# A change to a kernel

A Trainium2 kernel in Tile. Each change is traced through the code before it is run; then its result is given, and at the end why.

## The inputs

The reference program's inputs, by name, type and shape:

~~~text
x: float32 [16, 64, 256]
ctx_768: float32 [16, 1024, 192]
L0_xattn_Wq: float32 [256, 256]
L0_xattn_bq: float32 [256]
L0_xattn_Wk: float32 [256, 192]
L0_xattn_bk: float32 [256]
L0_xattn_Wv: float32 [256, 192]
L0_xattn_bv: float32 [256]
L0_attn_w_qkv: float32 [256, 768]
L0_attn_ln_w: float32 [256]
L0_attn_w_proj: float32 [256, 256]
L0_ffn_gate_w: float32 [8, 256]
L0_ffn_w1: float32 [8, 256, 704]
L0_ffn_w2: float32 [8, 704, 256]
L0_ffn_w3: float32 [8, 256, 704]
L0_ffn_sw1: float32 [256, 384]
L0_ffn_sw2: float32 [384, 256]
L0_ffn_sw3: float32 [256, 384]
L1_xattn_Wq: float32 [256, 256]
L1_xattn_bq: float32 [256]
L1_xattn_Wkv: float32 [512, 192]
L1_xattn_bkv: float32 [512]
L1_xattn_Wo: float32 [256, 256]
L1_xattn_bo: float32 [256]
L1_attn_attention_mask: int32 [4, 512]
L1_attn_ln_attn_g: float32 [256]
L1_attn_ln_attn_b: float32 [256]
L1_attn_Wq: float32 [256, 256]
L1_attn_bq: float32 [256]
L1_attn_Wk: float32 [256, 256]
L1_attn_bk: float32 [256]
L1_attn_Wv: float32 [256, 256]
L1_attn_bv: float32 [256]
L1_attn_ln_conv_g: float32 [256]
L1_attn_ln_conv_b: float32 [256]
L1_attn_conv_w: float32 [256, 64, 4]
L1_attn_conv_b: float32 [256]
L1_attn_ln_boom_g: float32 [256]
L1_attn_ln_boom_b: float32 [256]
L1_attn_Wb: float32 [1024, 256]
L1_attn_bb: float32 [1024]
L1_attn_Wu: float32 [256, 1024]
L1_attn_bu: float32 [256]
L1_ffn_router_W: float32 [256, 8]
L1_ffn_router_b: float32 [8]
L1_ffn_W1: float32 [8, 256, 1024]
L1_ffn_b1: float32 [8, 1024]
L1_ffn_W2: float32 [8, 1024, 256]
L1_ffn_b2: float32 [8, 256]
L2_xattn_Wq: float32 [256, 512]
L2_xattn_Wk: float32 [192, 512]
L2_xattn_Wv: float32 [192, 512]
L2_xattn_Wo: float32 [512, 256]
L2_xattn_bo: float32 [256]
L2_attn_theta_log: float32 [128]
L2_attn_nu_log: float32 [128]
L2_attn_gamma_log: float32 [128]
L2_attn_B_re: float32 [128, 256]
L2_attn_B_im: float32 [128, 256]
L2_attn_C_re: float32 [256, 128]
L2_attn_C_im: float32 [256, 128]
L2_attn_D: float32 [256]
L2_ffn_Wg: float32 [256, 8]
L2_ffn_bg: float32 [8]
L2_ffn_W1: float32 [8, 256, 1024]
L2_ffn_W2: float32 [8, 256, 1024]
L2_ffn_W3: float32 [8, 1024, 256]
L3_xattn_Wq: float32 [256, 512]
L3_xattn_Wk: float32 [192, 512]
L3_xattn_Wv: float32 [192, 512]
L3_xattn_Wo: float32 [512, 256]
L3_xattn_bo: float32 [256]
L3_attn_in_proj_w: float32 [256, 1024]
L3_attn_conv_w: float32 [512, 1, 3]
L3_attn_conv_b: float32 [512]
L3_attn_x_proj_w: float32 [512, 544]
L3_attn_dt_proj_w: float32 [512, 512]
L3_attn_dt_proj_b: float32 [512]
L3_attn_out_proj_w: float32 [512, 256]
L3_attn_A_log: float32 [512, 16]
L3_attn_D_param: float32 [512]
L3_ffn_k0: bool [512, 1024]
L3_ffn_k1: bool [1024, 1024]
L3_ffn_k2: bool [1024, 256]
L3_ffn_s0: float32 []
L3_ffn_s1: float32 []
L3_ffn_s2: float32 []
~~~

## The kernel

This version passes the check below. Parts that the changes do not touch are left out, as marked.

~~~python
from contextlib import ExitStack, nullcontext
from types import SimpleNamespace
import numpy as np
import concourse.bass as bass
import concourse.tile as tile
from concourse import mybir
from concourse.masks import make_causal_mask, make_identity, make_upper_triangular
F32 = mybir.dt.float32
I32 = mybir.dt.int32
U8 = mybir.dt.uint8
AF = mybir.ActivationFunctionType
ALU = mybir.AluOpType
AX = mybir.AxisListType
PSUM = bass.MemoryType.PSUM
B, S, D = 16, 64, 256
T = B * S
NT = T // 128
KEYS, CD = 1024, 192
HC = CD // 2
NK = KEYS // 128
E = 8
# ... lines 22 to 32 left out
CHUNK = 256
NC = T // CHUNK
class Net:
# ... lines 36 to 70 left out
        at = VEC_AT[name] + n
# ... lines 72 to 76 left out
    def pack(self, ahead=True):
        k = self.at
        self.at += 1
        self.start_pack(k)
        if ahead:
            self.start_pack(k + 1)
        return self.loaded.pop(k)
# ... lines 84 to 86 left out
    def carve(self, rows, *shape):
        n = int(np.prod(shape))
        v = self.ring_tile[:rows, self.ring_at : self.ring_at + n]
        self.ring_at += n
        assert self.ring_at <= RING
        if len(shape) == 2:
            v = v.rearrange("p (a b) -> p a b", b=shape[1])
        elif len(shape) == 3:
            v = v.rearrange("p (a b c) -> p a b c", b=shape[1], c=shape[2])
        return v
    def load(self, name, n=None):
        src = self.a[name] if n is None else self.a[name][n]
        w = self.carve(*src.shape)
        self.nc.sync.dma_start(w, src)
        return w
    def load_row(self, name):
        src = self.a[name]
        w = self.carve(1, src.shape[-1])
        self.nc.sync.dma_start(w, src)
        return w
    def load_ctx_weights(self, name, row):
        w = self.carve(HC + 1, 2, self.a[name].shape[-1])
# ... lines 109 to 147 left out
    def more_ctx(self, pool):
        for _ in range(2):
            n = len(self.ctx)
            cT = pool.tile([128, 2, KEYS], F32, name=f"ctxT{n}")
            self.nc.gpsimd.memset(cT[HC : HC + 1, 1, :], 1.0)
            ck = pool.tile([128, NK, CD], F32, name=f"ctx{n}")
            self.ctxT.append(cT)
            self.ctx.append(ck)
    def fetch_ctx(self, b, tokens=True):
        nc = self.nc
        n = self.ctx_n % len(self.ctx)
        self.ctx_n += 1
        cT, ck = self.ctxT[n], self.ctx[n]
        nc.sync.dma_start(
            cT[:HC], self.a["ctxT"][b].rearrange("(c p) k -> p c k", p=HC)
        )
        if tokens:
            nc.sync.dma_start(ck, self.a["ctx"][b])
        return cT, ck
# ... lines 167 to 170 left out
        self.nc.vector.tensor_reduce(nmx, sc, AX.X, ALU.max, negate=True)
        p = self.lp.tile([128, KEYS], F32, tag="p", bufs=2, name="p")
        self.nc.scalar.activation(p, sc, AF.Exp, bias=nmx, accum_out=sums)
        return p
    def keys_first(self, p, between=lambda: None):
        pT = self.lp.tile([128, NK, 128], F32, tag="pT", bufs=self.n_pT, name="pT")
        for g in range(2):
            ps = self.room_t([128, 4, 128])
            for u in range(4):
                at = (g * 4 + u) * 128
                self.nc.tensor.transpose(ps[:, u, :], p[:, at : at + 128], self.ident)
            if g or self.spare_dve:
                self.nc.scalar.copy(pT[:, 4 * g : 4 * g + 4, :], ps)
            else:
                self.nc.vector.tensor_copy(pT[:, 0:4, :], ps)
            if not g:
                between()
        return pT
    def averages(self, o, sums):
        r = self.small.tile([128, 1], F32, name="av_r")
        self.nc.vector.reciprocal(r, sums)
        on = self.lp.tile([128, CD + 1], F32, tag="on", bufs=2, name="on")
        self.nc.gpsimd.memset(on[:, CD:], 1.0)
        self.nc.vector.tensor_scalar(on[:, :CD], o, r, None, ALU.mult)
        return on
    def staggered(self, first, second, items):
        held = None
        for x in items:
            got = (x, first(x))
            if held is not None:
                second(*held)
            held = got
        second(*held)
    def pack_L0_first(self):
        self.slot()
# ... lines 206 to 221 stand in the diff
        self.spare_dve = True
        self.tag, self.tag_bufs = "t", 2
        self.hid_tag, self.hid_bufs = "pT", self.n_pT
        self.more_ctx(self.lp)
        self.norm_x()
        hT = self.hT
        def fetch(i):
            got = [self.fetch_ctx(2 * i + par, tokens=False) for par in range(2)]
            for par, (_, ck) in enumerate(got):
                nc.sync.dma_start(ck, self.a["ctx"][2 * i + par])
            return got
        with self.tc.manual_schedule(engines={mybir.EngineType.PE}):
            qT = self.act.tile([128, 2, T], F32, tag="htok", name="qT")
            for half in range(2):
                cols = bass.ts(half, 512)
                for o in range(2):
                    ps = self.misc([128, 512])
                    self.mm(ps, [(wq[:, c, o * 128 : (o + 1) * 128], hT[:, c, cols]) for c in range(2)])
                    nc.vector.tensor_scalar(
                        qT[:, o, cols], ps, self.col("L0x_bq", o), D**-0.5, ALU.add, ALU.mult
                    )
            qp = self.lp.tile([HC + 1, 2, T], F32, name="qp")
            for half in range(2):
                cols = bass.ts(half, 512)
                for ch in range(2):
                    rows = HC + ch
                    ps = self.misc([rows, 512])
                    self.mm(ps, [(wk[:, o, ch * HC : ch * HC + rows], qT[:, o, cols]) for o in range(2)])
                    self.evict(qp[:rows, ch, cols], ps)
            ctxs = {i: fetch(i) for i in range(2)}
            wqkv, wproj = self.load("L0a_wqkv"), self.load("L0a_wproj")
            attn = self.causal_attention(wqkv, wproj)
            def scores(i):
                ctx = ctxs.pop(i) if i in ctxs else fetch(i)
                if i == 2:
                    self.gate_w = self.load("L0f_gateT")
                    self.shared = tuple(self.load(f"L0f_{n}") for n in ("sw1", "sw3", "sw2"))
                sc = self.lps.tile([128, KEYS], F32, tag="sc", bufs=2, name="sc")
                for kh in range(2):
                    keys = bass.ts(kh, 512)
                    for ch in range(2):
                        for par in range(2):
                            b = 2 * i + par
                            nc.tensor.matmul(
                                sc[64 * par : 64 * par + 64, keys], qp[: HC + ch, ch, b * S : (b + 1) * S],
                                ctx[par][0][: HC + ch, ch, keys], start=ch == 0, stop=ch == 1,
                            )
                    if not kh:
                        attn.go()
                sums = self.one_sum()
                return ctx, sums, self.exp_rows(sc, sums)
            def averaged(i, ctx, sums, pT):
                o = self.misc([128, CD])
                for t in range(NK):
                    for par in range(2):
                        nc.tensor.matmul(
# ... lines 278 to 285 stand in the diff
                nc.tensor.transpose(ps[:HC, 0, :], on[:, :HC], self.ident)
                nc.tensor.transpose(ps[: HC + 1, 1, :], on[:, HC:], self.ident)
                onT = self.lp.tile([HC + 1, 2, 128], F32, tag="onT", bufs=2, name="onT")
                nc.vector.tensor_copy(onT[:HC, 0, :], ps[:HC, 0, :])
                nc.scalar.copy(onT[: HC + 1, 1, :], ps[: HC + 1, 1, :])
                return onT
            def output(i, onT):
                po = self.misc([128, D])
                self.mm(po, [(onT[: HC + ch, ch, :], wv[: HC + ch, ch, :]) for ch in range(2)])
                self.add_to_x(i, po)
# ... lines 296 to 309 stand in the diff
                attn.go()
# ... lines 311 to 319 stand in the diff
                    while k == 2 and attn.turned < NC:
                        yield
                    yield from self.shared_part(k)
            shared = parts()
            while attn.go():
                next(shared, None)
            for _ in shared:
                pass
        self.spare_dve, self.sb = False, None
    def pack_heads64(self, l):
        self.slot()
        wq, wkT, wv, wo = (self.load(f"{l}x_{n}") for n in ("Wq", "WkT", "Wv", "Wo"))
        bo = self.carve(128, D)
        self.nc.sync.dma_start(bo, self.a[f"{l}x_bo"][0].partition_broadcast(128))
        wv0, wv1 = (v.rearrange("p (n d) -> p n d", d=64) for v in (wv[:, :512], wv[:, 512:]))
        rooms = self.carve(40, 4, 128), self.carve(128, 4, 128), self.carve(128, 4, 128)
        return wq, wkT, wv0, wv1, wo, bo, rooms, (self.carve(128, 4, D), self.carve(128, 8, 64))
    def fetch_cut_ctx(self, b, tokens=True):
        nc = self.nc
        n = self.ctx_n % len(self.ctx)
        self.ctx_n += 1
        cT = self.ctxT[n].rearrange("p c k -> p (c k)")
        ck = self.ctx[n]
        src = self.a["ctxT"][b]
        nc.sync.dma_start(cT[:, :KEYS], src[:128])
        for kh in range(2):
            nc.sync.dma_start(cT[64 * kh : 64 * kh + 64, KEYS : KEYS + 512], src[128:, bass.ts(kh, 512)])
        if tokens:
            nc.sync.dma_start(ck, self.a["ctx"][b])
        return cT, ck
    def heads64(
        self, large=None, breathe=lambda place: None, finished=lambda i: None, first=lambda: None
    ):
        nc = self.nc
        wq, wkT, wv0, wv1, wo, bo, (sels, rb, vT), self.spent = self.pack()
        large = large or self.misc
        qpT, hT = {}, {}
        nc.gpsimd.iota(
            sels.rearrange("p h (r d) -> p h r d", r=2), pattern=[[1, 4], [32, 2], [0, 64]], base=0,
# ... lines 359 to 374 left out
        def queries(i):
# ... lines 376 to 382 left out
            qpT[i] = qT, [
                [self.lp.tile([128, 8, S], F32, tag=f"qp{n}", bufs=3, name=f"qp{n}") for _ in range(2)]
                for n in range(2)
            ]
        def with_keys(i, n):
            qT, qp = qpT[i]
            ps = [large([128, 4, 2, S]) for _ in range(2)]
# ... lines 390 to 401 left out
        def scores(i, par, g, sums, ctx, between):
            qp = qpT[i][1]
            sc = [self.lps.tile([128, KEYS], F32, tag="sc", bufs=2, name="sc") for _ in range(2)]
            for n in range(2):
                if n and between is not None:
                    with_keys(*between)
                for u in range(2):
                    h = 4 * g + 2 * u
                    for kh in range(2):
                        rows = slice(64 * kh, 64 * kh + 64) if n else slice(0, 128)
                        at = slice(KEYS, KEYS + 512) if n else bass.ts(kh, 512)
                        nc.tensor.matmul(
                            sc[u][:, bass.ts(kh, 512)],
                            qp[n][par][rows, h : h + 2, :].rearrange("p h q -> p (h q)"), ctx[0][rows, at],
# ... lines 416 to 431 left out
        def averages(x, pT, ck, onT):
# ... lines 433 to 438 left out
            for t in range(NK):
                for r in range(2):
                    cols = slice(64 * r, 64 * r + 64)
                    nc.tensor.matmul(
                        o2[cols, :].rearrange("p (u q) -> p u q", u=2), ck[:, t, 128:], pT[:, t, :, cols],
                        start=t == 0, stop=t == NK - 1,
                    )
            for t in range(NK):
                nc.tensor.matmul(
                    o, ck[:, t, :128], pT[:, t].rearrange("p u q -> p (u q)"), start=t == 0, stop=t == NK - 1
# ... lines 449 to 469 left out
        def values(onT):
            ps = [self.misc([128, 2, 128]) for _ in range(2)]
# ... lines 472 to 490 left out
        with self.tc.manual_schedule(engines={mybir.EngineType.PE}):
# ... lines 492 to 499 left out
            for k in range(len(steps) + 2):
                now = due = None
                if k < len(steps):
# ... lines 503 to 509 left out
                    if not g:
                        ctx = self.fetch_cut_ctx(2 * i + par)
                    now = {"x": x, "ctx": ctx, "onT": onT, "sums": sums}
                due, tile = tile, None
                breathe(0)
                if one is not None:
                    pT = self.lp.tile([128, NK, 2, 128], F32, tag="pT", bufs=1, name="pT")
# ... lines 517 to 525 left out
                if now is not None:
                    between = (i + 1, g) if par and i + 1 < NT else None
                    now["p"] = scores(*x, sums, ctx, between)
                breathe(3)
                if due is not None:
                    values(due["onT"])
                if one is not None:
                    averages(one["x"], pT, one["ctx"][1], one["onT"])
                if due is not None:
                    output(due["x"][0])
                    finished(due["x"][0])
                if one is not None and one["x"][1:] == (1, 1):
                    tile = one
                if now is not None and (par, g) == (0, 1):
                    if i + 2 < NT:
                        normalized(i + 2)
                    if i + 1 < NT:
                        queries(i + 1)
                one = now
    def pair_masks(self, pool=None):
        nc = self.nc
        pool = pool or self.lp
        of = pool.tile([8, 2, 128], I32, name="of")
        nc.gpsimd.iota(of, pattern=[[128, 2], [1, 128]], base=0, channel_multiplier=0)
        nc.vector.tensor_scalar(of, of, 4, None, ALU.logical_shift_right)
        mine = pool.tile([8, 2], F32, name="mine")
        sel = pool.tile([8, 2, 2, 128], F32, name="sel")
        head = sel[:, 1]
        nc.vector.tensor_copy(head, of)
        for h in range(2):
            nc.vector.tensor_scalar(mine[:, h : h + 1], self.lane[:8], 2.0, float(h), ALU.mult, ALU.add)
            nc.vector.tensor_scalar(sel[:, h], head, mine[:, h : h + 1], None, ALU.is_equal)
        own = pool.tile([128, 2], F32, name="own")
        nc.vector.tensor_scalar(own, self.pair4, 4.0, None, ALU.mult)
# ... lines 560 to 568 stand in the diff
                lw[:, c, :], self.pair4, self.col("L0a_lnw", c), self.col("L0a_lnw", c), ALU.mult, ALU.mult
            )
        sel, own = self.pair_masks(sb)
        self.routed = self.route_setup(2)
        def normalized(i, o):
            x = self.xs[:, i, :]
            mv, rs = self.norm_tile(x, 1e-5)
# ... lines 576 to 584 stand in the diff
            yield
            hT = sb.tile([128, 2, 128], F32, tag="hTs", bufs=3, name="hTs")
            self.evict(hT, self.transposed(o))
            yield
            yield
            ps = self.misc([128, 2, D])
            self.mm(ps.rearrange("p a b -> p (a b)"), [(hT[:, c, :], wqkv[:, c, :512]) for c in range(2)])
            sq = sb.tile([128, D], F32, tag="sq", bufs=3, name="sq")
            ss = self.small.tile([128, 2], F32, name="ss")
            for j in range(2):
                nc.scalar.activation(sq, ps[:, j, :], AF.Square, accum_out=ss[:, j : j + 1])
            nc.vector.tensor_scalar(ss, ss, 1.0 / D, 1e-6, ALU.mult, ALU.add)
            rr = self.small.tile([128, 2], F32, name="rr")
            nc.gpsimd.tensor_tensor(rr, ss, self.nhalf.to_broadcast([128, 2]), ALU.pow)
            nc.vector.tensor_tensor(qk, ps, rr.unsqueeze(2).to_broadcast([128, 2, D]), ALU.mult)
            pv = self.misc([128, D])
            self.mm(pv, [(hT[:, c, :], wqkv[:, c, 512:]) for c in range(2)])
            nc.scalar.copy(v, pv)
            for _ in range(3):
                yield
            pt = self.lps.tile([128, 2, 2, 128], F32, tag="t", bufs=2, name="pt")
            for j in range(2):
                for c in range(2):
                    nc.tensor.transpose(pt[:, j, c, :], qk[:, j, c * 128 : (c + 1) * 128], self.ident)
            for c in range(2):
                nc.vector.tensor_tensor(
                    qs[:, c], pt[:, 0, c, :].rearrange("p (b s) -> p b s", s=S).unsqueeze(2).to_broadcast([128, 2, 2, S]),
                    lw[:, c, :].unsqueeze(1).unsqueeze(3).to_broadcast([128, 2, 2, S]), ALU.mult,
                )
            nc.scalar.copy(kT, pt[:, 1])
            yield
            yield
            sc = [self.lps.tile([128, 2, 512], F32, tag="sc", bufs=2, name="sc") for _ in range(2)]
            for c in range(2):
                for b in range(2):
                    for j in range(4):
                        rows = slice(32 * j, 32 * j + 32)
                        at = (2 * c + b) * S
                        self.mm(
                            sc[j // 2][:, j % 2, at : at + S],
                            [(qs[rows, c, b].rearrange("p h q -> p (h q)"), kT[rows, c, b * S : (b + 1) * S])],
                        )
            sums = sb.tile([128, 2, 8], F32, tag="sums", bufs=3, name="sums")
            for jp in range(2):
# ... lines 629 to 637 left out
                nc.scalar.activation(p16[:, jp], sm, AF.Exp)
                nc.vector.tensor_reduce(sums[:, jp], p16[:, jp], AX.X, ALU.add)
            for _ in range(3):
                yield
            for jp in range(2):
                ps = self.lps.tile([128, 4, 128], F32, tag="t", bufs=2, name="pt")
                for n in range(4):
                    nc.tensor.transpose(
                        ps[:, n, :], p16[:, jp, 2 * n : 2 * n + 2].rearrange("p b k -> p (b k)"), self.ident
                    )
                self.evict(p16T[jp], ps)
# ... lines 649 to 651 left out
                r.rearrange("p b (c j) -> p j c b", j=4), sums.rearrange("p jp (u c b) -> p (jp u) c b", c=2, b=2)
            )
            yield
            pr = self.misc([8, 2, 128])
            for b in range(2):
                nc.tensor.transpose(pr[:, b, :], r[:, b, :], self.ident)
            rT = sb.tile([8, 2, 128], F32, tag="rT", bufs=3, name="rT")
            nc.scalar.copy(rT, pr)
            o = self.lps.tile([128, 2, 512], F32, tag="sc", bufs=2, name="o")
            for c in range(2):
                for par in range(2):
                    rows = slice(64 * par, 64 * par + 64)
                    for j in range(4):
                        n = 4 * c + j
                        nc.tensor.matmul(
                            o[32 * j : 32 * j + 32, par, c * 128 : c * 128 + 128],
                            v[rows, 32 * n : 32 * n + 32], p16T[j // 2][rows, 2 * (j % 2) + c, :], start=True, stop=True,
                        )
            o = o[:, :, : 4 * S].rearrange("p r (c n) -> p r c n", c=2)
            ym = sb.tile([128, 2, 2, S], F32, tag="ym", bufs=3, name="ym")
            nc.vector.tensor_scalar(ym, o[:, :, :, :S], own[:, 0:1], None, ALU.mult)
            for par in range(2):
                nc.vector.scalar_tensor_tensor(
                    ym[:, par], o[:, par, :, S:], own[:, 1:2], ym[:, par], ALU.mult, ALU.add
                )
            yield
            ps = self.misc([128, 2, 2, S])
            for c in range(2):
                self.mm(ps[:, c], [(sel[:, h, c, :], rT[:, :, 64 * h : 64 * h + 64]) for h in range(2)])
            yT = sb.tile([128, 2, 2, S], F32, tag="yT", bufs=3, name="yT")
            nc.vector.tensor_tensor(
                yT.rearrange("p c r q -> p r c q"), ym, ps.rearrange("p c r q -> p r c q"), ALU.mult
            )
            yield
            yield
# ... lines 687 to 692 stand in the diff
        def routing(g):
            if not g:
                self.htok = self.act.tile([128, NT, D], F32, tag="htok", name="htok")
                self.hT = self.act.tile([128, 2, T], F32, tag="hT", name="hT")
            for t in range(2):
                i = 2 * g + t
                normalized(i, self.htok[:, i, :])
                self.keep_row(i)
            for _ in range(2):
                yield
            for t in range(2):
                i = 2 * g + t
                cols = slice(i * 128, (i + 1) * 128)
                self.evict(self.hT[:, :, cols], self.transposed(self.htok[:, i, :]))
                yield
            ps = self.misc([128, 2, E])
            for t in range(2):
                cols = slice((2 * g + t) * 128, (2 * g + t + 1) * 128)
                self.mm(ps[:, t, :], [(self.hT[:, c, cols], self.gate_w[:, c, :]) for c in range(2)])
            s.turned = g + 1
            for _ in self.route(self.routed, ps, 2 * g):
# ... lines 714 to 722 stand in the diff
            if s.behind and next(s.behind[0], s) is s:
                s.behind.pop(0)
            return s.work or s.next < NT or s.behind
        s.go = go
        return s
    def pack_L1_xattn(self):
        self.slot()
        return tuple(self.load(f"L1x_{n}") for n in ("WqT", "K", "V", "Wo")) + (self.load_row("L1x_bo"),)
    def L1_xattn(self):
        nc = self.nc
        wq, wk, wv, wo, bo = self.pack()
        sel, own = self.pair_masks()
        sels = [self.lp.tile([40, 2, 128], F32, name=f"sels{n}") for n in range(2)]
        rTs = [self.lp.tile([40, 2, S], F32, name=f"rT{n}") for n in range(2)]
        for t in sels + rTs:
            nc.gpsimd.memset(t, 0.0)
        for h in range(2):
            nc.sync.dma_start(sels[0][32 * h : 32 * h + 8], sel[:, h])
            for half in range(2):
                at = 64 * half
                nc.sync.dma_start(sels[1][32 * h : 32 * h + 8, :, at : at + 64], sel[:, h, :, 64 - at : 128 - at])
        bias = self.lp.tile([128, D], F32, name="bias")
        def biases():
            bv = self.lp.tile([128, 2, 128], F32, name="bv")
            for c in range(2):
                nc.vector.tensor_scalar(bv[:, c, :], self.ones, self.col("L1x_bv", c), None, ALU.mult)
            ps = self.misc([128, D])
            self.mm(ps, [(bv[:, c, :], wo[:, c, :]) for c in range(2)] + [(self.ones[:1, :], bo)])
            nc.scalar.copy(bias, ps)
        qs = {}
        def queries(i):
            self.carry(i)
            mv, rs = self.norm_tile(self.xs[:, i, :], 1e-5)
            o = self.lp.tile([128, D], F32, tag="o", bufs=2, name="o")
            nc.vector.tensor_scalar(o, self.xs[:, i, :], mv[:, 0:1], rs, ALU.subtract, ALU.mult)
# ... lines 758 to 765 left out
            qs[i] = [self.lp.tile([128, 2, 2, 2, S], F32, tag=f"qs{n}", bufs=3, name=f"qs{n}") for n in range(2)]
            for m in range(2):
                for h in range(2):
                    nc.vector.tensor_scalar(
                        qs[i][0][:, m, :, h, :], ps[:, m, :].rearrange("p (b s) -> p b s", s=S),
                        self.col("L1x_bq", m), self.pair4[:, h : h + 1], ALU.add, ALU.mult,
                    )
            for r in range(2):
                nc.sync.dma_start(qs[i][1][64 * r : 64 * r + 64], qs[i][0][64 - 64 * r : 128 - 64 * r])
            yield
        kv = {}
        def keys_values(b):
            cT, _ = self.fetch_cut_ctx(b, tokens=False)
            kT = self.lp.tile([128, 2, KEYS], F32, tag="kT", bufs=2, name="kT")
            v = self.lp.tile([128, NK, D], F32, tag="v", bufs=2, name="v")
            kv[b] = kT, v
            def half(kh):
                return slice(64 * kh, 64 * kh + 64)
            def keys(o):
                cols = slice(o * 128, (o + 1) * 128)
                ps = [self.misc([128, 512]) for _ in range(2)]
                for kh in range(2):
                    nc.tensor.matmul(ps[kh], wk[:, kh, cols], cT[:, bass.ts(kh, 512)], start=True, stop=False)
                for kh in range(2):
                    nc.tensor.matmul(
                        ps[kh], wk[half(kh), 2, cols], cT[half(kh), KEYS : KEYS + 512], start=False, stop=True
                    )
                nc.vector.tensor_scalar(kT[:, o, :512], ps[0], self.col("L1x_bk", o), None, ALU.add)
                nc.scalar.activation(kT[:, o, 512:], ps[1], AF.Identity, bias=self.col("L1x_bk2", o))
            def values(s):
                ps = [self.misc([128, 2, D]) for _ in range(2)]
                for u in range(2):
                    at = (2 * s + u) * 128
                    for kh in range(2):
                        nc.tensor.matmul(
                            ps[kh][:, u, :], cT[:, 512 * kh + at : 512 * kh + at + 128], wv[:, 0, :],
                            start=u == 0, stop=False,
                        )
                for u in range(2):
                    at = (2 * s + u) * 128
                    for kh in range(2):
                        nc.tensor.matmul(
                            ps[kh][:, u, :], cT[half(kh), KEYS + at : KEYS + at + 128], wv[half(kh), 1, :],
                            start=False, stop=u == 1,
                        )
                for kh in range(2):
                    self.evict(v[:, 4 * kh + 2 * s : 4 * kh + 2 * s + 2, :], ps[kh])
            return [lambda: keys(0), lambda: values(0), lambda: keys(1), lambda: values(1)]
        def scores(b, g, sums):
            kT = kv[b][0]
            sc = [self.lps.tile([128, KEYS], F32, tag="sc", bufs=2, name="sc") for _ in range(2)]
            c = g // 2
            for kh in range(2):
                at = bass.ts(kh, 512)
                for u in range(2):
                    j = (2 * g + u + 2 * kh) % 4
                    rows = slice(32 * j, 32 * j + 32)
                    self.mm(
                        sc[u][:, at],
                        [(qs[b // 2][kh][rows, c, b % 2].rearrange("p h q -> p (h q)"), kT[rows, c, at])],
                    )
            return [self.exp_rows(sc[u], sums[:, 2 * g + u : 2 * g + u + 1]) for u in range(2)]
        def averages(b, g, pT, o):
            v = kv[b][1]
            for t in range(NK):
                for u in range(2):
                    n = 2 * g + u
                    j = (n + 2 * t) % 4
                    nc.tensor.matmul(
                        o[32 * j : 32 * j + 32, t % 2, n // 4, :], v[:, t, 32 * n : 32 * n + 32], pT[u][:, t, :],
                        start=t < 2, stop=t >= NK - 2,
# ... lines 837 to 861 left out
        with self.tc.manual_schedule(engines={mybir.EngineType.PE, mybir.EngineType.DVE}):
            biases()
            for piece, turn in zip(keys_values(0), (None, *[queries(0)] * 3)):
                piece()
                if turn is not None:
                    next(turn)
        with self.tc.manual_schedule(engines={mybir.EngineType.PE}):
            held, work = None, {}
            one, two = queries(1), queries(2)
            ahead = (one,), (one, two), (one, two), (two,)
            steps = [(b, g) for b in range(B) for g in range(4)]
            for k in range(len(steps) + 4):
                now, pT = None, []
                if held is not None:
                    hb, hg, p, hs = held
                    for u in range(2):
                        pT.append(self.keys_first(p[u]))
                if k < len(steps):
# ... lines 880 to 883 left out
                    if not k:
                        more.pop(0)()
                    now = (b, g, scores(b, g, sums), sums)
                for piece in work.pop((k, "early"), ()):
                    piece()
                if k < len(steps):
                    if more:
                        more.pop(0)()
                    if not b:
                        for turn in ahead[g]:
                            next(turn)
                    elif b % 2 == 0 and g < 3 and b // 2 + 2 < NT:
                        if not g:
                            ahead = queries(b // 2 + 2)
                        next(ahead)
# ... lines 899 to 902 left out
                for piece in work.pop((k, "late"), ()):
                    piece()
                if held is not None and hg == 3:
# ... lines 906 to 909 left out
                    work[k + 1, "early"] = [lambda hs=hs, par=par, rT=rTs[i % 2]: shares(hs, par, rT)]
                    if par:
                        work[k + 2, "early"] = [lambda ym=ym, rT=rTs[i % 2]: weigh(ym, rT)]
                        work[k + 3, "late"] = [lambda i=i, ym=ym: project(i, ym)]
# ... lines 914 to 931 left out
    def gate_softmax(self, ps):
        nc = self.nc
        n = ps.shape[1]
        _, mx = self.over_experts(ps, ALU.max, "g_mx")
# ... lines 936 to 938 left out
        r, _ = self.over_experts(p, ALU.add, "g_sum")
# ... lines 940 to 942 left out
    def first_largest(self, x, name, m=None):
        nc = self.nc
        n = x.shape[1]
        _, mx = self.over_experts(x, ALU.max, f"{name}_mx")
# ... lines 947 to 949 left out
        _, at = self.over_experts(m, ALU.max, f"{name}_at")
        nc.vector.tensor_tensor(m, m, at, ALU.is_equal)
        return m
    def two_largest(self, x, m1=None, m2=None):
# ... lines 954 to 956 left out
        rest = self.gate("t_rest", n)
        nc.vector.scalar_tensor_tensor(rest, m1, -3e38, x, ALU.mult, ALU.add)
        m2 = self.first_largest(rest, "t2", m2)
# ... lines 960 to 962 left out
    def route_setup(self, k):
        r = SimpleNamespace()
# ... lines 965 to 968 left out
        at = self.act.tile([128, 2, NT], I32, tag="route_at", name="route_at")
        r.at = [at[:, n] for n in range(k)]
        r.seen = self.routes.tile([128, E], F32, tag="route_seen", name="route_seen")
# ... lines 972 to 982 left out
    def route(self, r, logits, first, weighed=None, among_chosen=False):
# ... lines 984 to 986 left out
        tiles = slice(first, first + n)
        p = logits if among_chosen else self.gate_softmax(logits)
        masks = [m[:, tiles, :] for m in r.masks]
        if len(masks) == 2:
            _, both = self.two_largest(p, *masks)
# ... lines 992 to 998 left out
        at = pool.tile([128, k, n], F32, bufs=self.gate_bufs, name="s_at")
        for m, to in zip(masks, (at[:, x] for x in range(k))):
# ... lines 1001 to 1010 left out
        for x in range(k):
            for i in range(n):
# ... lines 1013 to 1018 left out
                which.append((w, c))
# ... lines 1020 to 1026 left out
        if among_chosen:
            _, mx = self.over_experts(p, ALU.max, "g_mx")
# ... lines 1029 to 1032 left out
            g, _ = self.over_experts(w, ALU.add, "g_sum")
# ... lines 1034 to 1061 left out
    def L0_ffn(self):
# ... lines 1063 to 1065 left out
        with self.tc.manual_schedule(engines={mybir.EngineType.PE}):
            experts, part = self.block_experts(self.routed, L0_BLOCKS), self.shared_part(NC - 1)
            next(experts)
            for _ in range(2):
                next(part)
            next(experts, None)
            for _ in part:
# ... lines 1073 to 1098 left out
    def ranks(self, mask, seen, place):
        nc = self.nc
        n = mask.shape[1]
        ahead = self.gate("ahead", n)
        for i in range(n):
            nc.vector.tensor_copy(ahead[:, i, :], seen) if not i else nc.vector.tensor_tensor(
                ahead[:, i, :], ahead[:, i - 1, :], mask[:, i - 1, :], ALU.add
            )
        nc.vector.tensor_tensor(seen, ahead[:, n - 1, :], mask[:, n - 1, :], ALU.add)
        def flat(x):
            return x.rearrange("p i e -> p (i e)")
        def rank():
            ps = self.misc([128, n, E])
            self.mm(flat(ps), [(self.upto, flat(mask)), (self.ones, flat(ahead))])
            nc.vector.tensor_tensor(place, ps, mask, ALU.mult)
        return rank
    def block_experts(self, r, n_blocks, later=False):
# ... lines 1116 to 1133 left out
        of = self.lp.tile([128, n_blocks], F32, name="of")
# ... lines 1135 to 1141 left out
        at = self.lp.tile([128, n_blocks], F32, name="at_block")
# ... lines 1143 to 1155 left out
        if later:
            rows = self.routes.tile([128, n_blocks], I32, name="rows_later")
            behind = self.lp.tile([128, n_blocks], F32, name="behind")
            nc.vector.scalar_tensor_tensor(behind, at, 0.0, of, ALU.mult, ALU.add)
            nc.vector.tensor_scalar(rows, behind, self.lane, None, ALU.add)
            self.rows[1:] = [rows] * (n_blocks - 1)
        for m, to in zip(r.masks, r.at):
# ... lines 1163 to 1165 left out
            slot, _ = self.over_experts(t, ALU.add, "back_r")
# ... lines 1167 to 1193 left out
    def carry(self, i, room=None, tag="back", bufs=4):
        if self.routed is None:
            return
        for n, (at, g) in enumerate(zip(self.routed.at, self.routed.gates)):
            y = self.lp.tile([128, D], F32, tag=tag, bufs=bufs, name="back") if room is None else room[:, n, :]
# ... lines 1199 to 1239 left out
    def L2_ffn(self):
        nc = self.nc
        self.routed = r = self.route_setup(2)
        for _ in self.route(r, self.logits, 0, among_chosen=True):
# ... lines 1244 to 1253 left out
        for k, m in enumerate(r.masks):
            t = self.gate("l2_t")
            nc.vector.tensor_tensor(t, late, m, ALU.mult)
            out, _ = self.over_experts(t, ALU.add, f"l2_late{k}")
            nc.vector.tensor_tensor(t, r.place, first.unsqueeze(1).to_broadcast([128, NT, E]), ALU.add)
            nc.vector.tensor_tensor(t, t, m, ALU.mult)
            slot, _ = self.over_experts(t, ALU.add, f"l2_slot{k}")
# ... lines 1261 to 1265 left out
        for e in range(E):
            w1, w2, w3 = self.pack()
            if e == 3:
                self.early = [
# ... lines 1270 to 1272 left out
                for w, n in zip(self.early, ("xT", "dt")):
# ... lines 1274 to 1302 left out
    def pack_L1_attn(self):
        self.slot()
        cv = self.carve(128, 2, 4, 128)
        self.nc.sync.dma_start(cv, self.a["L1a_conv"])
        return cv, self.load("L1a_WqT"), self.load("L1a_WkT"), self.load("L1a_WvT")
    def pack_L1_boom(self):
# ... lines 1309 to 1311 left out
        b2 = self.carve(E, D)
        self.nc.sync.dma_start(b2, self.a["L1f_b2"])
        return boom, gate, b2
    def L1_attn(self):
        nc = self.nc
        (cv, *qkv), ((wb, wu, bu), (rw, rb), b2) = self.pack(), self.pack(ahead=False)
# ... lines 1318 to 1358 left out
        by_features = [None] * NC
        def part(p):
# ... lines 1361 to 1387 left out
            for m, name in zip(qkv, "qkv"):
                ps = self.misc([128, 2, CHUNK])
                got.append(features(p, name))
# ... lines 1391 to 1400 left out
            for y in (k, v):
                flat = q.rearrange("p c t -> p (c t)")
                nc.vector.tensor_tensor_scan(flat, later, flat, 0.0, ALU.mult, ALU.add)
# ... lines 1404 to 1445 left out
        def routing(first):
# ... lines 1447 to 1454 left out
            for piece, _ in enumerate(self.route(routed, ps, first, gates)):
                if first and not piece:
                    experts = self.block_experts(routed, L1_BLOCKS, True)
                    next(experts)
                yield
            if first:
                next(experts, None)
            yield
            gTs = []
            for t in range(4):
                pg = self.misc([E, 128])
                nc.tensor.transpose(pg, gates[:, t, :], self.ident)
                gTs.append(self.lp.tile([E, 128], F32, tag="gT", bufs=4, name="gT"))
# ... lines 1468 to 1475 left out
        with self.tc.manual_schedule(engines={mybir.EngineType.PE}):
            parts = [part(0), part(1), routing(0), part(2), part(3), routing(4)]
            for p in turns:
                next(parts[int(p)])
        self.start_pack(self.at)
        self.routed, self.gate_bufs = routed, 1
    def pack_L2_attn(self):
# ... lines 1483 to 1485 left out
        d = self.carve(128, D)
        self.nc.sync.dma_start(d, self.a["L2a_D"].partition_broadcast(128))
        return br, bi, cr[:, 0, :], ci[:, 0, :], d
    def L2_xattn_attn(self):
        with self.tc.manual_schedule(engines={mybir.EngineType.PE}):
            lru = self.recurrence()
            self.heads64(breathe=lru.go, finished=lru.more)
            self.start_pack(self.at)
            while lru.go():
                pass
    def recurrence(self):
        nc = self.nc
        s = SimpleNamespace(ready=0, next=0, work=None)
        w = []
        ex = self.lp.tile([128, 4], F32, name="ex")
        at = VEC_AT["L2a_logs"]
# ... lines 1502 to 1546 left out
        def flat(x):
            return x.rearrange("p b s -> p (b s)")
        def chunk(k):
            if not w:
                w.extend(self.pack(ahead=False))
            br, bi, cr, ci, dd = w
            os = []
            for t in range(2):
                x = self.xs[:, 2 * k + t, :]
                mv, rs = self.norm_tile(x, 1e-5)
                os.append(self.lp.tile([128, D], F32, tag="os", bufs=2, name="os"))
# ... lines 1558 to 1568 left out
            for n, m in enumerate((br, bi)):
# ... lines 1570 to 1572 left out
                nc.scalar.activation(flat(u), ps, AF.Copy, scale=gamma)
                bu.append(u)
# ... lines 1575 to 1584 left out
            nc.vector.tensor_tensor_scan(flat(gr), decay, flat(ur), 0.0, ALU.mult, ALU.add)
            nc.vector.tensor_tensor_scan(flat(gi), decay, flat(ui), 0.0, ALU.mult, ALU.add)
# ... lines 1587 to 1593 left out
            nc.vector.scalar_tensor_tensor(flat(hn), flat(hn), -1.0, flat(t2), ALU.mult, ALU.subtract)
            for _ in range(2):
                yield
            for t in range(2):
                po = self.misc([128, D])
                at = slice(t * 128, (t + 1) * 128)
                self.mm(po, [(flat(hr)[:, at], cr), (flat(hn)[:, at], ci)])
# ... lines 1601 to 1620 left out
        def go(place=0):
            if place == 3:
                return
            if s.work is None and s.next < NC and s.ready >= 2 * s.next + 2:
                s.work = chunk(s.next)
                s.next += 1
            if s.work is not None and next(s.work, s) is s:
                s.work = None
            return s.work is not None or s.next < NC
        def more(i):
            s.ready = i + 1
        s.go, s.more = go, more
        return s
    def pack_L3_attn(self):
        self.slot()
        shape = {n: self.a[f"L3a_{n}"].shape for n in ("in", "bc", "out")}
        got = self.carve(*shape["in"]), self.carve(128, 4, 512), self.carve(*shape["bc"]), self.carve(*shape["out"])
        return *got, self.carve(128, 8, 256)
    def fetch_L3_ffn(self, room):
        got = []
        for (name, f), to in zip((("L3f_k0", 1024), ("L3f_k1", 1024), ("L3f_k2", D)), room):
# ... lines 1642 to 1644 left out
            got.append(v)
        return got
    def L3(self, ctx_pool):
        tc, nc = self.tc, self.nc
        with ExitStack() as stack:
# ... lines 1650 to 1657 left out
            with (
                tc.tile_pool(name="sb_L3x", bufs=1, side="left", reuse_waits="tile") as self.lp,
                tc.tile_pool(name="ps_L3x", bufs=1, space=PSUM, reuse_waits="tile") as self.lps,
            ):
                self.heads64(
                    lambda shape: self.lps.tile(shape, F32, tag="t", bufs=2, name="large"),
                    lambda place: ssm.go(), ssm.more, ssm.first,
# ... lines 1665 to 1670 left out
            for i in range(0, NT, 2):
                while ssm.done < i + 2:
                    ssm.go(hurry=2)
                for n, share in enumerate(dense(i, 2)):
                    if i or n > 1:
                        ssm.go(share, hurry=2)
    def state_space(self):
# ... lines 1678 to 1681 left out
        s = SimpleNamespace(ready=0, done=0, rate=1.1, credit=0.0, prepared=0, started=0)
        al = self.sb.tile([128, 4 * N], F32, name="al")
        at = VEC_AT["L3a_A"]
# ... lines 1685 to 1694 left out
        def rooms(pool, name, n):
# ... lines 1696 to 1699 left out
        def first():
            w.extend(self.pack(ahead=False))
            x, dt = self.early
# ... lines 1703 to 1707 left out
        def weights():
            for n, to in zip(("in", "bc", "out"), (w[0], w[2], w[3])):
# ... lines 1710 to 1713 left out
        def prepare(k):
            win, wdt, wbc, *_ = w
            ug = ugs[k % 2]
            os = []
            for t in range(2):
                x = self.xs[:, 2 * k + t, :]
                mv, rs = self.norm_tile(x, 1e-5)
                os.append(self.sb.tile([128, D], F32, tag="os", bufs=2, name="os"))
# ... lines 1722 to 1773 left out
        def fetch(k, c, jp):
            got = []
            for j in range(2):
# ... lines 1777 to 1781 left out
                got.append(rep)
            return got
        def items(k):
# ... lines 1785 to 1797 left out
            for at, (c, jp) in enumerate(slots):
# ... lines 1799 to 1802 left out
                for half in range(2):
                    for j in range(2):
                        das.append(das.pop(0))
# ... lines 1806 to 1817 left out
                        flat = h.rearrange("p g t -> p (g t)")
                        nc.vector.tensor_tensor_scan(
                            flat, da.rearrange("p g b s -> p (g b s)"), flat, 0.0, ALU.mult, ALU.add
# ... lines 1821 to 1849 left out
        s.prep, s.work = weights(), None
        def go(share=1.0, hurry=1):
            for _ in range(hurry):
                if s.prep is None and s.prepared < NC and s.ready >= 2 * s.prepared + 2 and s.prepared <= s.done // 2 + 1:
                    s.prep = prepare(s.prepared)
                got = None if s.prep is None else next(s.prep, s)
                if got is s:
                    s.prepared += s.prep.gi_code is prepare.__code__
                    s.prep = None
                if got is WAIT:
                    break
            if s.work is None and s.started < s.prepared:
                s.work = items(s.started)
                s.started += 1
            self.spare_dve = s.work is not None
            s.credit = min(s.credit + share * s.rate, 2 * s.rate)
            while s.work is not None and s.credit >= 1:
                s.credit -= 1
                if next(s.work, s) is s:
                    s.work = None
        def more(i):
            s.ready = i + 1
        s.go, s.more, s.first = go, more, first
        s.x = rooms(self.sb, "x", 6)
        s.rep = rooms(self.sb, "rep", 4)
        s.xn = s.repn = 0
        return s
    def dense_setup(self):
# ... lines 1878 to 1896 left out
        sc = self.lp.tile([128, 3], F32, name="sc")
# ... lines 1898 to 1905 left out
        def dense(first, tiles):
# ... lines 1907 to 1914 left out
            def layer(name, w, x, chunks, k):
                r = self.lp.tile([128, 8, CHUNK], F32, tag=name, bufs=1, name=name)
                for m in range(8):
# ... lines 1918 to 1920 left out
                    if m % 2 or chunks > 2:
                        next(others, None)
# ... lines 1923 to 1987 left out
    def run(self, layers):
# ... lines 1989 to 2000 left out
        self.loaded, self.at, self.ctx_n = {}, 0, 0
        def layer(name):
            side = "left" if "xattn" in name or name == "L0_first" else "right"
            with (
                tc.tile_pool(name=f"sb2_{name}", bufs=1, side="right", reuse_waits="tile")
                if name == "L0_first" else nullcontext() as sb,
                tc.tile_pool(name=f"sb_{name}", bufs=1, side=side, reuse_waits="tile") as self.lp,
                tc.tile_pool(
# ... lines 2009 to 2017 left out
        with (
            tc.tile_pool(name="const", bufs=1) as const,
            tc.tile_pool(name="ring", bufs=2) as self.ring,
            tc.tile_pool(name="act", bufs=1) as self.act,
            tc.tile_pool(name="small", bufs=4) as self.small,
            tc.tile_pool(name="hbm", bufs=1, space=bass.MemoryType.DRAM) as hbm,
        ):
            self.hs = hbm.tile([T + 1, D], F32, name="hs")
            self.ys = hbm.tile([L0_BLOCKS * 128, D], F32, name="ys")
            self.dus = [hbm.tile([512, 2, CHUNK], F32, name=f"dus{k}") for k in range(NC)]
            self.bcs = [hbm.tile([32, CHUNK], F32, name=f"bcs{k}") for k in range(NC)]
# ... lines 2029 to 2032 left out
            ctx = tc.tile_pool(name="ctx", bufs=1)
            self.ctxT, self.ctx = [], []
            self.more_ctx(ctx.__enter__())
            with tc.tile_pool(name="routes", bufs=1) as self.routes:
                for name in layers[:-1]:
                    layer(name)
            self.L3(ctx)
# ... lines 2040 to 2058 left out
def arrange(i):
# ... lines 2060 to 2073 left out
    turned = np.arange(D).reshape(2, 2, 64)[:, ::-1].reshape(D)
# ... lines 2075 to 2077 left out
        at = slice(64 * (g % 2), 64 * (g % 2) + 64)
        blocks[at, g // 2, :, at] = conv[g].transpose(1, 2, 0)
    vec = {
        "L0x_bq": cols(i["L0_xattn_bq"]), "L0a_lnw": cols(i["L0_attn_ln_w"]), "L1x_bq": cols(i["L1_xattn_bq"]),
        "L1x_bk": cols(k_b), "L1x_bk2": cols(k_b[turned]), "L1x_bv": cols(v_b),
# ... lines 2083 to 2093 left out
    out = {
        "x": by_partition(i["x"].reshape(T, D)),
        "ctx": i["ctx_768"].reshape(B, NK, 128, CD).transpose(0, 2, 1, 3),
        "ctxT": i["ctx_768"].transpose(0, 2, 1),
        "vecs": np.concatenate([vec[n] for n, _ in VECS], 1),
# ... lines 2099 to 2104 left out
        "L1x_K": np.concatenate([k_w[:128], k_w[:128, turned], k_w[128:], k_w[128:, turned]]),
        "L1x_V": np.concatenate([v_w, v_w[128:]]),
        "L1x_Wo": np.concatenate([i["L1_xattn_Wo"].T, i["L1_xattn_Wo"].T[turned]]), "L1x_bo": row(i["L1_xattn_bo"]),
# ... lines 2108 to 2160 left out
~~~

## The check

Each version is built for the chip and then run in the instruction-level simulator with its race detector on. The run must end, and the outputs must be finite and agree with the reference within bounds. A version can fail by a data race, a semaphore race, a deadlock, NaN or inf, wrong values, a read of memory that it has not written, or a refusal by the build. The simulator fills memory that was never written with NaN and refuses most reads of bytes that still belong to an earlier tile. Tile gives a tile its slot at its first write; tiles of one tag take their slots in the order in which the code first writes them, while other ready work may be reordered; a deadlock over slots is found when the kernel is built.

## Change 1, to the kernel above

~~~diff
--- before.py
+++ after.py
@@ -206,16 +206,13 @@
         return self.load("L0x_WqT"), self.load("L0x_Wk"), self.load_ctx_weights("L0x_WvT", "L0x_bv")
     def pack_L0_room(self):
         self.slot()
-        rooms = []
-        for _ in range(3):
-            p16 = self.carve(128, 2, 8, S)
-            qk = p16[:, 0].rearrange("p n k -> p (n k)").rearrange("p (a d) -> p a d", d=D)
-            p16T = self.carve(128, 2, 4, 128)
-            early = p16T.rearrange("p j n q -> p (j n q)")
-            qs = early[:, :512].rearrange("p (c b q) -> p c b q", c=2, b=2)
-            kT = early[:, 512:768].rearrange("p (c q) -> p c q", c=2)
-            rooms.append((qs, kT, self.carve(128, D), qk, p16, [p16T[:, j] for j in range(2)]))
-        return rooms
+        return [self.L0_room(self.carve(128, 1024), self.carve(128, 1024), self.carve(128, D)) for _ in range(3)]
+    def L0_room(self, p16, early, v):
+        qk = p16[:, :512].rearrange("p (a d) -> p a d", d=D)
+        qs = early[:, :512].rearrange("p (c b q) -> p c b q", c=2, b=2)
+        kT = early[:, 512:768].rearrange("p (c q) -> p c q", c=2)
+        p16T = early.rearrange("p (j n q) -> p j n q", j=2, n=4)
+        return qs, kT, v, qk, p16.rearrange("p (j n k) -> p j n k", j=2, n=8), [p16T[:, j] for j in range(2)]
     def L0_first(self):
         nc = self.nc
         wq, wk, wv = self.pack(ahead=False)
@@ -278,8 +275,6 @@
                             o[64 * par : 64 * par + 64, :], pT[:, t, 64 * par : 64 * par + 64], ctx[par][1][:, t, :],
                             start=t == 0, stop=t == NK - 1,
                         )
-                    if t == NK // 2 - 1:
-                        attn.go()
                 return self.averages(o, sums)
             def by_features(on):
                 ps = self.misc([128, 2, 128])
@@ -296,14 +291,12 @@
             held = tail = None
             for n in range(NT + 2):
                 got = (n, *scores(n)) if n < NT else None
-                attn.go()
                 if tail is not None:
                     onT = by_features(tail[1])
                 attn.go()
                 if held is not None:
                     i, ctx, sums, p = held
                     pT = self.keys_first(p, attn.go)
-                attn.go()
                 if tail is not None:
                     output(tail[0], onT)
                     attn.ready = tail[0] + 1
@@ -311,9 +304,10 @@
                 tail = None
                 if held is not None:
                     tail = i, averaged(i, ctx, sums, pT)
-                attn.go()
-                attn.go()
                 held = got
+            for cT, ck in zip(self.ctxT[2:], self.ctx[2:]):
+                flat = cT.rearrange("p c k -> p (c k)")
+                attn.rooms.append(self.L0_room(flat[:, :1024], flat[:, 1024:], ck.rearrange("p n d -> p (n d)")[:, :D]))
             del self.ctxT[2:], self.ctx[2:]
             def parts():
                 for k in range(3):
@@ -560,9 +554,8 @@
         return sel, own
     def causal_attention(self, wqkv, wproj):
         nc = self.nc
-        s = SimpleNamespace(ready=0, next=0, turned=0, work=[], behind=[])
+        s = SimpleNamespace(ready=0, next=0, turned=0, rest=0, work=[], behind=[], rooms=[])
         sb = self.sb
-        rooms = []
         lw = sb.tile([128, 2, 2], F32, name="lw")
         for c in range(2):
             nc.vector.tensor_scalar(
@@ -576,9 +569,10 @@
             nc.vector.tensor_scalar(o, x, mv[:, 0:1], rs, ALU.subtract, ALU.mult)
             return o
         def tile(i):
-            if not rooms:
-                rooms.extend(self.pack(ahead=False))
-            qs, kT, v, qk, p16, p16T = rooms[i % 3]
+            if not i:
+                s.rooms.extend(self.pack(ahead=False))
+            room = s.rooms.pop(0)
+            qs, kT, v, qk, p16, p16T = room
             qs = qs.rearrange("p c b (h q) -> p c b h q", h=2)
             o = normalized(i, sb.tile([128, D], F32, tag="os", bufs=3, name="os"))
             yield
@@ -687,6 +681,7 @@
             po = self.misc([128, D])
             self.mm(po, [(yT[:, c].rearrange("p r q -> p (r q)"), wproj[:, c, :]) for c in range(2)])
             self.add_to_x(i, po)
+            s.rooms.append(room)
             if i % 2:
                 s.behind.append(routing(i // 2))
             yield
@@ -714,9 +709,11 @@
                 yield
                 yield
         def go():
-            if len(s.work) < 3 and s.next < s.ready:
+            s.rest -= 1
+            if (s.rooms or not s.next) and s.next < s.ready and s.rest <= 0:
                 s.work.append(tile(s.next))
                 s.next += 1
+                s.rest = 3
             for w in list(s.work):
                 if next(w, s) is s:
                     s.work.remove(w)
~~~

### Trace

1. Hunks in order.
 - `pack_L0_room` / `L0_room`: the same three rooms in the ring, cut by a helper from flat `p16`, `early` and `v`.
 - `averaged`: the `attn.go()` in the middle of the key loop goes.
 - Main loop: four more `attn.go()` calls go (after `scores`, after `keys_first`, two at the end).
 - After the loop: two further rooms are cut from `ctxT[2:]` and `ctx[2:]`, just before the `del`.
 - `causal_attention`: `rooms` moves to `s.rooms`, and `rest` is added.
 - `tile`: pops a room, and appends it again after `add_to_x`.
 - `go`: starts a tile only with a free room and three calls after the last start, in place of `len(s.work) < 3`.

2. Room shapes. Before, the carves were 2*8*64 = 1024, 2*4*128 = 1024 and 256 floats; now 1024, 1024 and 256 in the same order. `p16[:, :512]` is the old `p16[:, 0]`. `early` splits into `j=2, n=4, q=128`. `carve(128, 1024)` takes neither rearrange branch and stays two-dimensional. The views are identical.

3. Extra rooms. `cT` is `[128, 2, 1024]`, so `flat` has 2048 columns and both halves are 1024. `ck` is `[128, 8, 192]`, and its first 256 of 1536 columns serve as `v`. Are the context reads finished? The last come from `scores(7)` and `averaged(7)`, traced in iterations 7 and 8, before any room write; Tile orders the WAR. Does `tile` fill what it reads? `qk`, `v`, `qs`, `kT`, `p16` and `p16T` are written on all 128 partitions before their reads, so stale or unwritten context rows never matter. The slice is taken before `del`. This closes.

4. Empty room list at the first start. `(s.rooms or not s.next)` admits tile 0, and the same `go` advances it, so `s.rooms.extend(self.pack(ahead=False))` and `pop(0)` run at once. Later starts need a nonempty list, and each started generator pops in the same call. No pop meets an empty list.

5. Stages of `tile`, one per `next`, if its left-out lines hold no `yield`: 1 normalize; 2 `hTs`; 3 idle; 4 `ps`, `qk`, `v`; 5 and 6 idle; 7 `pt`, `qs`, `kT`; 8 idle; 9 the two `sc` tiles; 10 and 11 idle; 12 `p16T`; 13 `pr`, `o` (tag `sc`), `ym`; 14 `yT`; 15 idle; 16 `po`, room returned, `s.behind.append(...)` for odd i; 17 end.

6. Calls left per iteration: S inside `scores` (n < 8), X after `by_features`, K inside `keys_first` (n from 1 to 8). `attn.ready = tail[0] + 1` first becomes 1 in iteration 2, after that iteration's three calls. So S of iteration 3 is useful call 1, starting tile 0. S of iteration 4 is call 4 and starts tile 1; call 7 starts tile 2. At call 10 no room is free.

7. Can the call inside `scores` deadlock on tag `sc`? It sits between the halves of a score tile holding one of two slots; stage 9 there would need both slots while PE order puts the second half later. With starts at calls 1, 4 and 7, stage 9 falls at calls 9, 12 and 15, which are K of iterations 5, 6 and 7. Stage 13 of tile 0 falls at call 13, which is S of iteration 7; it needs one `sc` tile, so the other slot suffices. Iteration 7 has the last S. This suspicion closes. The `bufs=3` work tags have lifetimes of a few calls at a spacing of three, and they close too.

8. The tail. Iteration 8 has X and K (calls 16 and 17), and iteration 9 has only X (call 18). Tile 0 returns its room at call 16, and tile 3 starts at call 17. Tile 1, started at call 4, reaches stage 16 at call 4 + 15 = 19. Call 19 is the first one of `while attn.go():`. Hence when the loop ends, `routing(0)` has not been created and `turned` is 0.

9. What does `next(shared, None)` then read? `parts` has one guard, `while k == 2 and attn.turned < NC:`; for k = 0 and k = 1 it goes directly to `yield from self.shared_part(k)`. Chunk k is 256 tokens, two tiles, the same pair that `routing(k)` puts into `self.hT`.

10. Call 19 by hand. Tile 1's stage 16 appends `routing(0)`; the same `go` runs its first stage: `self.hT = self.act.tile(... tag="hT" ...)`, a new tile, then `normalized` and `keep_row`, then the first of two yields. `go` returns true and `next(shared, None)` enters `shared_part(0)`. The new `self.hT` has no write yet. Call 20 gives the second idle yield. Call 21 does `self.evict(self.hT[:, :, cols], ...)` for tile 0, call 22 for tile 1. Call 23 sets `s.turned = 1`. Thus three entries to `shared_part(0)`, after calls 19, 20 and 21, come before its chunk is complete.

11. Was that covered before the change? Old useful calls: three in iteration 2, eight in each of iterations 3 to 7, seven in iteration 8, five in iteration 9, 55 in all. Tile 1 started at call 9 and reached stage 16 at 24; `routing(0)` filled its columns at 26 and 27. Tile 3 started at 25, reached stage 16 at 40, and `routing(1)` could fill its columns well before 55. Tile 5 started at 41 and reached stage 16 only at 56, in the final loop. So chunks 0 and 1 were complete before `shared` began and chunk 2 was not, which is precisely why the guard names only k == 2. Removing the calls invalidates the unguarded cases.

12. The body of `shared_part` is left out. Its argument and `self.shared` (`sw1`, `sw3`, `sw2`) make it the shared expert on the normalized chunk, so it must consume chunk 0. Only several idle yields at its start, or its own test of routing progress, would save it; no printed line shows either. Tile dependencies cannot help: a read traced before the write does not wait for that later write.

13. Chunk 1 has the same exposure if part 0 finishes before `routing(1)`. Tile 3 started at 17 reaches stage 16 at 32, so its columns come no earlier than 34.

14. Weighing. Rooms, views, tags and the `sc` phase hold. The fault is the order in which code is traced: `shared_part(0)` is entered while the fresh `hT` has no written column for its chunk, on every schedule. If the body reads `hT` in its first pieces, the first symptom should be a read of a tile never written, or of bytes still another tile's. An old `hT` captured instead would give wrong values, which is less likely because `self.hT` is already rebound at call 19. The forecast is an unwritten read.

Verdict before the run: it reads memory that it has not written, or goes out of bounds (chance of passing: 10 in 100).

### Result

The version deadlocked.

~~~text
DeadlockException: Deadlock detected!
Tile route_seen_8947 (needed by I-8948, InstMemset from kernel.py::969) is waiting for a slot of tag 'route_seen' (without tag= or offset=, a tile's tag is its name) of pool 'routes' (bufs=1); all of that tag's slots are held by route_seen_332.
Tile on_949 (needed by I-950, InstMemset from kernel.py::193) is waiting for a slot of tag 'on' (without tag= or offset=, a tile's tag is its name) of pool 'sb_L0_first' (bufs=2); all of that tag's slots are held by on_668, on_798.
Tile sc_681 (needed by I-684, InstMatmult from kernel.py::52) is waiting for a slot of tag 'sc' (without tag= or offset=, a tile's tag is its name) of pool 'ps_L0_first' (bufs=2); all of that tag's slots are held by sc_675, sc_680.
Tile w_2462 (needed by I-2463, InstDMACopy from kernel.py::100) is waiting for a slot of tag 'w' (without tag= or offset=, a tile's tag is its name) of pool 'ring' (bufs=2); all of that tag's slots are held by w_151, w_444.
If the tiles on a line above must be live at the same time, raise bufs= for their tag or give some of them another tag.
  line 2155, in kernel: nc = program(arrays)
  line 2149, in program: with tile.TileContext(nc) as tc:
~~~

## Trying a fix

The message's `sc_681` is the second score tile of `tile`, waiting behind its sibling `sc_680` and `sc_675`. Four ids lie between 675 and 680: the first-half matmuls of `scores`, before `attn.go()`. `sc_675` cannot be released until its second half, queued later on PE. Step 5 missed one of two yields after `normalized`, step 6 the `attn.go()` before `tail = None`. Tile 0 starts there in iteration 2; four calls per iteration put the `sc` stage, tenth, inside `scores(5)`. The removed calls set this phase. The `on`, `w` and `route_seen` waits likely follow. Moving the call behind `exp_rows` supplies the missing release whatever the phase. Chunks 0 and 1 also need the routing guard of step 9: tile 3's routing still falls in the final loop.

~~~diff
--- before.py
+++ after.py
@@ -264,6 +264,4 @@
                                 ctx[par][0][: HC + ch, ch, keys], start=ch == 0, stop=ch == 1,
                             )
-                    if not kh:
-                        attn.go()
                 sums = self.one_sum()
                 return ctx, sums, self.exp_rows(sc, sums)
@@ -292,4 +290,5 @@
             for n in range(NT + 2):
                 got = (n, *scores(n)) if n < NT else None
+                attn.go()
                 if tail is not None:
                     onT = by_features(tail[1])
@@ -312,5 +311,5 @@
             def parts():
                 for k in range(3):
-                    while k == 2 and attn.turned < NC:
+                    while attn.turned < (NC if k == 2 else k + 1):
                         yield
                     yield from self.shared_part(k)
~~~

No attention stage is now traced while a score tile is half written, so both `sc` slots can be released before PE needs them. Starts stay at least three calls apart, within the `bufs=3` tags, and the two extra rooms remain. The guard ends because `turned` reaches `NC` before `attn.go()` returns false. The remaining risk is the left-out bodies of `shared_part` and `route`, with buffers held across yields at new phases; a pass is more likely than not. Chance of passing: 80 in 100.

The patched version passed the check.

The pass confirms that the slot loop is gone; the patched version was not run on a chip. Moving the call cures the fault and gives up the attention work between the key halves. The guard rests on the left-out `shared_part`, and no run tested it alone. "Chunks 0 and 1 also need the routing guard" is false for chunk 0: by the printed yields `turned` is 1 at call 25, before the final loop.

## Why change 1 failed

A step that takes both slots of a tag cannot be traced between two writes of a tile of that tag when `manual_schedule` fixes PE order: the second write, and so the release, stands behind it. Before the change nine calls per iteration put tile 0's tenth `next` on the call after `attn.ready` in iteration 3, outside any half-written score tile. Only that phase protected these lines.

On a chip. The build stops while the instructions are being ordered, so no program exists and nothing reaches a chip.

The trace in hindsight. Step 7 asked the right question and closed it on two wrong counts, the call missed in step 6 and the `yield` missed in step 5. The second is easy to overlook: the hunk ends `tile`'s normalization with `yield`, and the kernel's next printed line is another `yield` before `hT`.

Step 8 falls too. The failing version has 26 useful calls before the final loop, not 18. Tile 1 starts at call 5 and, if the left-out lines of `tile` hold no yield, creates `routing(0)` at call 21, so chunk 0 was ready. Step 11's eight calls per iteration were nine, and its 55 were 63; tile 5 then reaches its last stage no earlier than call 62. Its conclusion stands, since the columns of chunk 2 still come no earlier than call 64. Step 10's count by hand, step 12's exposure of chunk 0 and step 14's claims that the `sc` phase holds and that `shared_part(0)` meets an unwritten `hT` rest on these counts and fall with them.

Of the exposure, step 13 survives, moved: tile 3 starts no earlier than call 18, and `routing(1)` sets `turned` to 2 no earlier than call 38, inside the final loop. An early `shared_part(1)` is likely exposed, but no run reached it unguarded; the patched version makes it wait until `turned` is 2.

To carry over. When a change alters how many generator steps fall in a loop iteration, recount every call and every yield across hunk borders. Then check that no step needs more slots of a tag than are free or can be released before it, while a half-written tile of that tag holds one and its next write stands behind the step in a fixed engine order.
